# A change to a kernel

A Trainium2 kernel in raw Bass. Each change is traced through the code before it is run; then its result is given, and at the end why.

## The inputs

The reference program's inputs, by name, type and shape:

~~~text
L0_attn_hidden_states: float32 [8, 256, 256]
L0_attn_Wq: float32 [2048, 256]
L0_attn_bq: float32 [2048]
L0_attn_Wk: float32 [512, 256]
L0_attn_bk: float32 [512]
L0_attn_Wv: float32 [512, 256]
L0_attn_bv: float32 [512]
L0_attn_Wo: float32 [256, 2048]
L0_ffn_router_w: float32 [16, 256]
L0_ffn_expert_bias: float32 [16]
L0_ffn_gate_proj: float32 [16, 256, 224]
L0_ffn_up_proj: float32 [16, 256, 224]
L0_ffn_down_proj: float32 [16, 224, 256]
L0_c: float32 [8, 256]
L0_wmod: float32 [256, 1536]
~~~

## The kernel

This version passes the check below. Parts that the changes do not touch are left out, as marked.

~~~python
from contextlib import ExitStack
import concourse.bass as bass
from concourse import mybir
P = 128
F32 = mybir.dt.float32
F32R = mybir.dt.float32r
BF16 = mybir.dt.bfloat16
I32 = mybir.dt.int32
U32 = mybir.dt.uint32
ALU = mybir.AluOpType
ACT = mybir.ActivationFunctionType
AX_X = mybir.AxisListType.X
B, S, HID = 8, 256, 256
H, KVH, D = 16, 4, 128
GROUPS = H // KVH
KT = HID // P
TOK = B * S
CH = TOK // P
PAIRS = B // 2
PC = CH // PAIRS
PT = PC * P
E, TOPK, FF = 16, 4, 224
FH = FF // 2
LN_EPS, NORM_EPS = 1e-5, 1e-6
TILES = (TOK * TOPK + E * (P - 1)) // P
TILES += -TILES % 4
SLOTS = TILES * P
W2 = HID + 2
XR = 4
RING = 4
ROUTING_AT = 153 * 1024
STAGE = 512
def constants():
    import numpy as np
    eye = np.eye(P)
    iota = np.tile(np.arange(E), (P, 1))
    low = np.tile((np.arange(E)[None, :] < np.arange(E)[:, None]).reshape(1, E * E), (P, 1))
    before = np.arange(P)[:, None] < np.arange(P)[None, :]
    tiles = np.tile(np.arange(TILES), (P, 1))
    return np.concatenate([eye, iota, low, before, np.ones((P, P)), tiles], axis=1).astype(np.float32)
C_EYE, C_IOTA, C_LOW, C_TRI, C_TILE, C_END = 0, P, P + E, P + E + E * E, 3 * P + E + E * E, 3 * P + E + E * E + TILES
def adaln_block(nc, x_in, wqT, wkvT, woT, bqT, bkv, routerT, ebias, w_gu, w_down, cT, wmod, consts, out):
    mod_rows = nc.dram_tensor("mod_rows", (B, 4 * HID), F32).ap()
    x1_dram = nc.dram_tensor("x1_dram", (TOK, HID), F32).ap()
    xs_dram = nc.dram_tensor("xs_dram", (SLOTS, HID), F32).ap()
    ys_dram = nc.dram_tensor("ys_dram", (SLOTS, HID), F32).ap()
    with ExitStack() as ctx:
        keep = lambda name, shape, dt=F32: ctx.enter_context(nc.sbuf_tensor(name, shape, dt))
        ps_q = ctx.enter_context(nc.psum_tensor("ps_q", [P, 2, 512], F32))
        ps_d = ctx.enter_context(nc.psum_tensor("ps_d", [P, PC, 512], F32))
        ps_m = ctx.enter_context(nc.psum_tensor("ps_m", [P, 2, 512], F32))
# ... lines 52 to 63 left out
        rr = keep("rr", [P, 2, 2])
        rn = keep("rn", [P, 2, 2])
        with ExitStack() as attn:
            sb = lambda name, shape, dt=F32: attn.enter_context(nc.sbuf_tensor(name, shape, dt))
# ... lines 68 to 74 left out
            kvwo_hi, kvwo_lo = (sb(n, [P, 2, 2, 2, W2], F32R) for n in ("kvwo_hi", "kvwo_lo"))
            ks_hi, ks_lo = (sb(n, [P, 2, KVH, 2], F32R) for n in ("ks_hi", "ks_lo"))
            sq_hi, sq_lo = (sb(n, [P, 2, PT], F32R) for n in ("sq_hi", "sq_lo"))
# ... lines 78 to 80 left out
            acc = sb("acc", [P, PC, HID])
# ... lines 82 to 100 left out
        with ExitStack() as ffn:
            sb = lambda name, shape, dt=F32: ffn.enter_context(nc.sbuf_tensor(name, shape, dt))
# ... lines 103 to 112 left out
        with ExitStack() as route:
            sb = lambda name, shape, dt=F32: route.enter_context(nc.sbuf_tensor(name, shape, dt))
# ... lines 115 to 132 left out
        with ExitStack() as combine:
            sb = lambda name, shape, dt=F32: combine.enter_context(nc.sbuf_tensor(name, shape, dt))
# ... lines 135 to 138 left out
        s = {n: ctx.enter_context(nc.semaphore(n)) for n in (
# ... lines 140 to 144 left out
            "q_ready", "sq_f", "sq_hi", "sq_lo", "d_ready", "rn_step", "acc_done", "d3_scaled", "acc3_done",
            "x1_step", "x1_made", "h2_n", "h2_step",
            "cst_in", "h2_turned", "h2T_made", "logits", "route_step", "exp_done", "mask_made", "counted",
            "slots_made", "tiles_made", "scattered",
            "gu_in", "dn_in", "gw_hi", "gw_lo", *(f"xt_in{r}" for r in range(XR)), "x_turned", "xT_hi", "xT_lo", "gu_done", "silu_done", "mid_done",
            "m_turned", "mT_hi", "mT_lo", "down_done", "y_made", "y_out0", "y_out1",
            "lg_made", "gap_made", *(f"{n}{r}" for n in ("gathered", "x1_back", "o_out") for r in range(RING)), "gb_in", "sum_step", "o_made")}
        JOBS = 30
        job_T = lambda j, k: j * JOBS + (4 + k)
        job_KV = lambda j, c, v: j * JOBS + (6 + 2 * c + 2 * (c // 3) + v)
        job_kvT = lambda j, b: j * JOBS + (12 + 4 * b)
        job_ks = lambda j, b: j * JOBS + (13 + 4 * b)
        job_fold = lambda j, hp, b: j * JOBS + (18 + 2 * hp + b)
        bank = lambda n: ps_m[:, n % 2, :]
        HIS = 20
        hi_kvT = lambda j, b: j * HIS + 2 * b
        hi_ks = lambda j, b: j * HIS + (2 * b + 1)
        hi_fold = lambda j, hp, b: j * HIS + (4 + 2 * hp + b)
        carried = [0]
        def wait_from(eng, semaphore, value):
            if not (isinstance(value, int) and value == 0):
                eng.wait_ge(semaphore, value)
        def wait_apart(eng, semaphore, value):
            eng.wait_ge(semaphore, value)
            col = slice(carried[0] % 8, carried[0] % 8 + 1)
            carried[0] += 1
            if eng.engine == nc.vector.engine:
                eng.memset(carry_v[:, col], 0.0)
            else:
                eng.tensor_tensor(carry_g[:, col], half[:, 0:1], half[:, 0:1], ALU.add)
        def over_pairs(eng, body):
            body(0, False, True)
            with eng.Fori(1, PAIRS - 1) as j:
                body(j, True, True)
            body(PAIRS - 1, True, False)
        ALL_HEADS = 2 * H * PAIRS
        def over_tiles(eng, step):
            for t in range(4):
                step(t, t % XR, "LGX" + "A" * (t >= 1) + "D" * (t >= 2))
            with eng.Fori(1, TILES // XR - 1) as m:
                for n in range(XR):
                    step(m * XR + n, n, "LGXAD")
            for t in range(TILES - XR, TILES + 2):
                step(t, t % XR, "L" * (t + XR - 1 < TILES) + "X" * (t + 1 < TILES) + "G" * (t < TILES) + "A" * (t <= TILES) + "D")
        block = ctx.enter_context(nc.Block())
        @block.sync
        def _(sp):
            def load_x(j, arrived):
                sp.dma_start(x_sb[:, PC * j:PC * (j + 1), :],
                             x_in[PT * j:PT * (j + 1), :].rearrange("(c p) n -> p c n", p=P)).then_inc(arrived, 16)
# ... lines 195 to 223 left out
            def x1_rows(j):
# ... lines 225 to 227 left out
                else:
                    sp.wait_ge(s["x1_made"], j * PC)
                sp.dma_start(ga_rows, of_pair(0, HID)).then_inc(s["ga_in"], 16)
                if isinstance(j, int):
# ... lines 232 to 234 left out
                sp.dma_start(rows[:].rearrange("p b m n -> p b (m n)"), of_pair(HID, 3 * HID)).then_inc(s["rows_in"], 16)
                sp.wait_ge(s["x1_made"], j * PC + PC)
                sp.dma_start(x1_dram[bass.ds(j * PT, PT), :].rearrange("(c p) n -> p c n", p=P),
                             x_sb[:, bass.ds(j * PC, PC), :]).then_inc(s["x1_out"], 16)
# ... lines 239 to 244 left out
            def load_expert(e):
                sp.dma_start(gu_raw[:], w_gu[bass.ds(e, 1), :, :].rearrange("a (k p) n -> p (a k) n", p=P)).then_inc(s["gu_in"], 16)
                sp.dma_start(dn_raw[:], w_down[bass.ds(e, 1), :, :].rearrange("a (k p) n -> p (a k) n", p=FH)).then_inc(s["dn_in"], 16)
# ... lines 248 to 252 left out
            def load_tile(n, place):
                sp.dma_start(xt[:, place, :], xs_dram[bass.ds(n * P, P), :]).then_inc(s[f"xt_in{place}"], 16)
            def step(t, par, what):
                if "L" in what:
                    wait_from(sp, s["x_turned"], t)
                    load_tile(t + XR - 1, (par + XR - 1) % XR)
                if "D" in what:
                    sp.wait_ge(s["y_made"], t - 1)
                    sp.dma_start(ys_dram[bass.ds((t - 2) * P, P), :], y_sb[:, par % 2, :]).then_inc(s[f"y_out{par % 2}"], 16)
# ... lines 262 to 267 left out
            def store_chunk(c):
                sp.wait_ge(s["o_made"], c + 1)
                sp.dma_start(out[c * P:(c + 1) * P, :], o_sb[:, c % RING, :]).then_inc(s[f"o_out{c % RING}"], 16)
# ... lines 271 to 282 left out
        def _(pe):
            def product(dst, l_hi, l_lo, r_hi, r_lo, first, last):
                pe.matmul(dst, l_hi, r_hi, start=first, stop=False)
                pe.matmul(dst, l_hi, r_lo, start=False, stop=False)
                return pe.matmul(dst, l_lo, r_hi, start=False, stop=last)
            def modulation():
# ... lines 289 to 295 left out
                for n in range(2):
                    pe.wait_ge(s["misc_done"], n + 1)
                    for m in range(2):
                        for k in range(KT):
# ... lines 300 to 302 left out
            def T(j):
                pe.wait_ge(s["xn_ready"], j * PC + PC)
                for k in range(KT):
                    pe.wait_ge(s["misc_done"], job_T(j, k) - 1)
                    for c in range(PC):
                        last = pe.transpose(bank(k)[:, c * P:(c + 1) * P], xn[:, c, k * P:(k + 1) * P], ident[:])
                    last.then_inc(s["misc_ready"], 1)
            def KV(j, c):
                pe.wait_ge(s["hT_lo"], j * KT + KT)
                for v in range(2):
                    pe.wait_ge(s["misc_done"], job_KV(j, c, v) - 1)
                    tok = slice(c * P, (c + 1) * P)
                    for k in range(KT):
                        last = product(bank(v), hT_hi[:, k, tok], hT_lo[:, k, tok], wkv_hi[:, k, v, :], wkv_lo[:, k, v, :],
                                       k == 0, k == KT - 1)
                    last.then_inc(s["misc_ready"], 1)
            def state(j, b):
                pe.wait_ge(s["sk_lo"], j * PC + 2 * (b + 1))
                pe.wait_ge(s["v_lo"], j * PC + 2 * (b + 1))
                pe.wait_ge(s["misc_done"], job_kvT(j, b) - 1)
                for g in range(KVH):
                    gd = slice(g * D, (g + 1) * D)
                    for n in range(2):
                        c = 2 * b + n
                        last = product(bank(0)[:, gd], v_hi[:, c, gd], v_lo[:, c, gd], sk_hi[:, c, gd], sk_lo[:, c, gd],
                                       n == 0, n == 1)
                last.then_inc(s["misc_ready"], 1)
                pe.wait_ge(s["ksum_in"], j * 2 + (b + 1))
                pe.wait_ge(s["misc_done"], job_ks(j, b) - 1)
                for g in range(KVH):
                    last = pe.matmul(bank(1)[:, 2 * g:2 * g + 2], key_sums[:, b, g * D:(g + 1) * D], ones_f[:], start=True, stop=True)
                last.then_inc(s["misc_ready"], 1)
            def fold(j, hp, b):
                pe.wait_ge(s["misc_done"], job_fold(j, hp, b) - 1)
                gd = slice((hp // 2) * D, (hp // 2 + 1) * D)
                w_hi, w_lo = (w[:, 2 * hp:2 * hp + 2, :].rearrange("p h n -> p (h n)") for w in (wo_hi, wo_lo))
                product(bank(b), kvT_hi[:, b, gd], kvT_lo[:, b, gd], w_hi, w_lo, True, True).then_inc(s["misc_ready"], 1)
            def Q(j, h):
                wait_from(pe, s["sq_f"], j * H + (h - 1 if h >= 2 else 0))
                hd = slice(h * D, (h + 1) * D)
                for k in range(KT):
                    last = product(ps_q[:, h % 2, :], wq_hi[:, k, hd], wq_lo[:, k, hd], hT_hi[:, k, :], hT_lo[:, k, :],
                                   k == 0, k == KT - 1)
                last.then_inc(s["q_ready"], 1)
            def heads_out(j, h):
                pe.wait_ge(s["sq_lo"], j * H + (h + 1))
                for b in range(2):
                    pe.wait_ge(s["misc_done"], job_fold(j, h // 2, b) + 1)
                    wait_from(pe, s["acc_done"], j * (3 * H) + (3 * (h - 1) + 2 + b if h else 0))
                    if b == 1:
                        wait_from(pe, s["d3_scaled"], j * H + h)
                    r_hi, r_lo = (r[:, (h // 2) % 2, b, h % 2, :] for r in (kvwo_hi, kvwo_lo))
                    for c in (2 * b, 2 * b + 1):
                        tok = slice(c * P, (c + 1) * P)
                        last = product(ps_d[:, c, 0:W2], sq_hi[:, h % 2, tok], sq_lo[:, h % 2, tok], r_hi, r_lo, True, True)
                    last.then_inc(s["d_ready"], 1)
            def pair(j, before, after):
                pe.wait_ge(s["wst_lo"], 4)
                for b in range(2):
                    fold(j, 0, b)
                for h in range(H):
                    if h + 2 < H:
                        pe.wait_ge(s["wst_lo"], 4 * ((h + 2) // 4) + 4)
                        Q(j, h + 2)
                    if h // 2 + 1 < H // 2:
                        fold(j, h // 2 + 1, h % 2)
                    if after and h == H - 3:
                        T(j + 1)
                    heads_out(j, h)
                    if after and h == H - 2:
                        KV(j + 1, 0)
                if after:
                    prepare(j + 1)
            def prepare(j):
                KV(j, 1)
                KV(j, 2)
                state(j, 0)
                KV(j, 3)
                pe.wait_ge(s["wst_lo"], 2)
                Q(j, 0)
                Q(j, 1)
                state(j, 1)
# ... lines 385 to 395 left out
            def turn(c):
                if c >= PC:
                    pe.wait_ge(s["h2T_made"], c - PC + 1)
                for k in range(KT):
                    last = pe.transpose(ps_d[:, c % PC, k * P:(k + 1) * P], x_sb[:, c, k * P:(k + 1) * P], ident[:])
                last.then_inc(s["h2_turned"], 1)
            def logits(c):
                pe.wait_ge(s["h2T_made"], c + 1)
                if c >= 2:
                    pe.wait_ge(s["lg_made"], c - 1)
                for k in range(KT):
                    last = pe.matmul(ps_q[:, c % 2, 0:E], h2T[:, c % 2, k, :], router_sb[:, k, :], start=(k == 0), stop=(k == KT - 1))
                last.then_inc(s["logits"], 1)
# ... lines 409 to 463 left out
        def _(act):
            def copy_hi(dst, src):
                return act.activation(dst, src, ACT.Copy)
            def T(j, first=False):
                for k in range(KT):
                    act.wait_ge(s["misc_done"], job_T(j, k) + 1)
                    if not first:
                        act.wait_ge(s["q_ready"], j * H)
                    copy_hi(hT_hi[:, k, :], vf[:, k, :]).then_inc(s["hT_hi"], 1)
            def KV(j, c, first=False):
                act.wait_ge(s["misc_done"], job_KV(j, c, 0) + 1)
                wait_from(act, s["sk_f"], j * PC + c)
                act.activation(ke[:], kt[:, c % 2, :], ACT.Relu, scale=-1.0).then_inc(s["k_neg"], 1)
                act.wait_ge(s["k_neg"], j * PC + (c + 1))
                act.activation(ke[:], ke[:], ACT.Exp, scale=-1.0).then_inc(s["k_act"], 1)
                act.wait_ge(s["misc_done"], job_KV(j, c, 1) + 1)
                if not first:
                    act.wait_ge(s["misc_ready"], j * JOBS + (18 - JOBS))
                copy_hi(v_hi[:, c, :], vf[:, c % 2, :]).then_inc(s["v_hi"], 1)
                act.wait_ge(s["sk_f"], j * PC + (c + 1))
                copy_hi(sk_hi[:, c, :], kt[:, c % 2, :]).then_inc(s["sk_hi"], 1)
            def state(j, b):
                act.wait_ge(s["misc_ready"], job_kvT(j, b) + 1)
                copy_hi(kvT_hi[:, b, :], bank(0)).then_inc(s["misc_hi"], 1)
                act.wait_ge(s["misc_ready"], job_ks(j, b) + 1)
                copy_hi(ks_hi[:, b, :, :].rearrange("p g n -> p (g n)"), bank(1)[:, 0:2 * KVH]).then_inc(s["misc_hi"], 1)
            def fold(j, hp, b):
                act.wait_ge(s["misc_ready"], job_fold(j, hp, b) + 1)
                wait_from(act, s["d_ready"], j * (2 * H) + (4 * hp - 4 if hp >= 2 else 0))
                copy_hi(kvwo_hi[:, hp % 2, b, :, 0:HID], bank(b).rearrange("p (h n) -> p h n", h=2)).then_inc(s["misc_hi"], 1)
            def elu(j, h):
                act.wait_ge(s["q_ready"], j * H + (h + 1))
                wait_from(act, s["sq_lo"], j * H + (h - 1 if h >= 2 else 0))
                act.activation(qe[:, h % 2, :], ps_q[:, h % 2, :], ACT.Relu, bias=nbq_sb[:, h:h + 1], scale=-1.0).then_inc(s["q_neg"], 1)
                act.wait_ge(s["q_neg"], j * H + (h + 1))
                act.activation(qe[:, h % 2, :], qe[:, h % 2, :], ACT.Exp, scale=-1.0).then_inc(s["q_exp"], 1)
            def hi(j, h):
                act.wait_ge(s["sq_f"], j * H + (h + 1))
                wait_from(act, s["d_ready"], j * (2 * H) + (2 * h - 2 if h >= 2 else 0))
                copy_hi(sq_hi[:, h % 2, :], qe[:, h % 2, :]).then_inc(s["sq_hi"], 1)
            def pair(j, before, after):
                for b in range(2):
                    fold(j, 0, b)
                hi(j, 0)
                for h in range(H):
                    if h + 1 < H:
                        hi(j, h + 1)
                    if h >= 1:
                        scale3(j, h - 1)
                    if h + 2 < H:
                        elu(j, h + 2)
                    if h // 2 + 1 < H // 2:
                        fold(j, h // 2 + 1, h % 2)
                    if after and h == H - 3:
                        T(j + 1)
                    if after and h == H - 2:
                        KV(j + 1, 0)
                scale3(j, H - 1)
                if after:
                    prepare(j + 1)
            def scale3(j, h):
                act.wait_ge(s["rn_step"], j * (4 * H) + (4 * h + 4))
                if h == 0:
                    wait_from(act, s["x1_made"], j * PC)
                elif h >= 3:
                    act.wait_ge(s["acc3_done"], j * (H - 1) + (h - 2))
                act.activation(acc[:, 3, :] if h == 0 else d3[:, h % 2, :], ps_d[:, 3, 0:HID], ACT.Copy,
                               scale=rn[:, 1, 1:2]).then_inc(s["d3_scaled"], 1)
            def prepare(j, first=False):
                KV(j, 1, first)
                KV(j, 2, first)
                state(j, 0)
                KV(j, 3, first)
                elu(j, 0)
                elu(j, 1)
                state(j, 1)
            act.wait_ge(s["mod_in"], 96)
            act.wait_ge(s["bias_in"], 32)
            act.activation(nbq_sb[:], bq_sb[:], ACT.Copy, scale=-1.0).then_inc(s["nbq"], 1)
            act.wait_ge(s["nbq"], 1)
            act.activation(cs[:, :, 1, :], cs[:, :, 0, :], ACT.Exp, scale=-1.0).then_inc(s["silu_exp"], 1)
            for n in range(4):
                act.wait_ge(s["wkv_in"], 64)
                copy_hi(wkv_hi[:, n % 2, n // 2, :], wkv_raw[n]).then_inc(s["wkv_hi"], 1)
            T(0, first=True)
            KV(0, 0, first=True)
            prepare(0, first=True)
            over_pairs(act, pair)
            for c in range(CH):
                act.wait_ge(s["h2_turned"], c + 1)
                if c >= 2:
                    act.wait_ge(s["logits"], c - 1)
                act.activation(h2T[:, c % 2, :, :].rearrange("p k n -> p (k n)"), ps_d[:, c % PC, 0:HID], ACT.Copy).then_inc(s["h2T_made"], 1)
            act.wait_ge(s["gap_made"], 1)
            act.activation(weight[:], gap[:], ACT.Exp).then_inc(s["exp_done"], 1)
            def split_expert(e):
                act.wait_ge(s["gu_in"], e * 16 + 16)
                copy_hi(gu_hi[:, :, bass.ds(e, 1), :].rearrange("p k a n -> p k (a n)"), gu_raw[:]).then_inc(s["gw_hi"], 1)
                act.wait_ge(s["dn_in"], e * 16 + 16)
                copy_hi(dn_hi[:, :, bass.ds(e, 1), :].rearrange("p k a n -> p k (a n)"), dn_raw[:]).then_inc(s["gw_hi"], 1)
            with act.Fori(0, E) as e:
                split_expert(e)
            def x_hi(n, q):
                act.wait_ge(s["x_turned"], n + 1)
                if not (isinstance(n, int) and n < 2):
                    act.wait_ge(s["gu_done"], n - 1)
                copy_hi(xT_hi[:, q, :, :].rearrange("p k n -> p (k n)"), ps_d[:, q, 0:HID]).then_inc(s["xT_hi"], 1)
            def step(t, par, what):
                par %= 2
# ... lines 573 to 577 left out
                if "A" in what:
                    n, q = t - 1, 1 - par
                    act.wait_ge(s["m_turned"], n + 1)
                    if not (isinstance(n, int) and n < 2):
                        act.wait_ge(s["down_done"], n - 1)
                    copy_hi(mT_hi[:, q, :, :].rearrange("p i n -> p (i n)"), ps_d[0:FH, 2 + q, 0:2 * P]).then_inc(s["mT_hi"], 1)
                if "D" in what:
                    n = t - 2
# ... lines 586 to 592 left out
        def _(dve):
            def split(dst, src, hi):
                return dve.tensor_tensor(dst, src, hi.bitcast(F32), ALU.subtract)
            def silu_c():
                dve.wait_ge(s["silu_exp"], 1)
                dve.tensor_scalar(cs[:, :, 2, :], cs[:, :, 1, :], 1.0, None, ALU.add).then_inc(s["silu_step"], 1)
                dve.wait_ge(s["silu_step"], 1)
                dve.reciprocal(cs[:, :, 3, :], cs[:, :, 2, :]).then_inc(s["silu_step"], 1)
                dve.wait_ge(s["silu_step"], 2)
                dve.tensor_tensor(cs[:, :, 0, :], cs[:, :, 0, :], cs[:, :, 3, :], ALU.mult).then_inc(s["silu_step"], 1)
            def modulation():
                for m, dst in enumerate((sa_col, ca_col)):
                    dve.wait_ge(s["misc_ready"], m + 1)
                    dve.tensor_scalar(dst[:].rearrange("p k b -> p (k b)"), bank(m)[:, 0:KT * B], float(m), None,
                                      ALU.add).then_inc(s["misc_done"], 1)
                dve.wait_ge(s["misc_ready"], 4)
                for n in range(2):
                    dve.tensor_copy(gate_rows[:, 2 * n * HID:(2 * n + 2) * HID], bank(n)[0:B, :]).then_inc(s["misc_done"], 1)
                dve.wait_ge(s["misc_done"], 4)
                step = 0
                tmp = qe[0:B].rearrange("p a n -> p (a n)")
                for m in (0, 3):
                    g, sign, size = gate_rows[:, m * HID:(m + 1) * HID], tmp[:, 0:HID], tmp[:, HID:2 * HID]
                    dve.tensor_scalar(sign, g, 0.0, 2.0, ALU.is_ge, ALU.mult).then_inc(s["gate_step"], 1)
                    dve.scalar_tensor_tensor(size, g, -1.0, g, ALU.mult, ALU.max).then_inc(s["gate_step"], 1)
                    dve.wait_ge(s["gate_step"], step + 2)
                    dve.tensor_scalar(sign, sign, -1.0, None, ALU.add).then_inc(s["gate_step"], 1)
                    dve.wait_ge(s["gate_step"], step + 3)
                    dve.scalar_tensor_tensor(g, size, 0.25, sign, ALU.max, ALU.mult).then_inc(s["gate_step"], 1)
                    step += 4
                    dve.wait_ge(s["gate_step"], step)
                cb = gate_rows[:, 2 * HID:3 * HID]
                dve.tensor_scalar(cb, cb, 1.0, None, ALU.add).then_inc(s["gates"], 1)
            def moments(src, n, step, base):
                for c in range(n):
                    dve.bn_stats(stats[:, c, :], src(c)).then_inc(step, 1)
                wait_apart(dve, step, base + n)
                for c in range(n):
                    dve.bn_aggr(mv[:, c, :], stats[:, c, :]).then_inc(step, 1)
                dve.wait_ge(step, base + 2 * n)
                dve.tensor_scalar(ve[:, 0:n], mv[:, 0:n, 1], LN_EPS, None, ALU.add).then_inc(step, 1)
            def ln1_moments(j):
                dve.wait_ge(s["x_in0"], 16)
                if not (isinstance(j, int) and j == 0):
                    dve.wait_ge(s["x_in"], 16 * (PAIRS - 1))
                moments(lambda c: x_sb[:, bass.ds(j * PC + c, 1), :], PC, s["ln1_step"], j * (2 * PC + 1))
            def ln1_rows(j):
                dve.wait_ge(s["ln1_rstd"], j + 1)
                for c in range(PC):
                    dve.tensor_scalar(xn[:, c:c + 1, :], x_sb[:, bass.ds(j * PC + c, 1), :], mv[:, c, 0:1], rstd[:, c:c + 1],
                                      ALU.subtract, ALU.mult).then_inc(s["xn_ready"], 1)
            def T_turned(j):
                for k in range(KT):
                    dve.wait_ge(s["misc_ready"], job_T(j, k) + 1)
                    for b in range(2):
                        col = bass.ds(j * 2 + b, 1)
                        tok = slice(b * S, (b + 1) * S)
                        last = dve.tensor_scalar(vf[:, k, tok], bank(k)[:, tok], ca_col[:, k, col], sa_col[:, k, col], ALU.mult, ALU.add)
                    last.then_inc(s["misc_done"], 1)
            def T_lo(j):
                for k in range(KT):
                    dve.wait_ge(s["hT_hi"], j * KT + (k + 1))
                    split(hT_lo[:, k, :], vf[:, k, :], hT_hi[:, k, :]).then_inc(s["hT_lo"], 1)
            def KV(j, c):
                for v, dst in enumerate((kt, vf)):
                    if c == 2 and v == 0:
                        dve.wait_ge(s["ksum_in"], j * 2 + 1)
                    dve.wait_ge(s["misc_ready"], job_KV(j, c, v) + 1)
                    if v == 1 and c >= 2 and not (isinstance(j, int) and j == 0):
                        dve.wait_ge(s["v_lo"], j * PC + (c - 1))
                    dve.tensor_tensor(dst[:, c % 2, :], bank(v), bkv_sb[:, v, :], ALU.add).then_inc(s["misc_done"], 1)
                dve.wait_ge(s["k_act"], j * PC + (c + 1))
                dve.scalar_tensor_tensor(kt[:, c % 2, :], kt[:, c % 2, :], 1.0, ke[:], ALU.add, ALU.max).then_inc(s["sk_f"], 1)
                if isinstance(j, int) and j == 0:
                    dve.wait_ge(s["v_hi"], j * PC + (c + 1))
                    split(v_lo[:, c, :], vf[:, c % 2, :], v_hi[:, c, :]).then_inc(s["v_lo"], 1)
                dve.wait_ge(s["sk_hi"], j * PC + (c + 1))
                split(sk_lo[:, c, :], kt[:, c % 2, :], sk_hi[:, c, :]).then_inc(s["sk_lo"], 1)
            def state(j, b):
                dve.wait_ge(s["misc_hi"], hi_kvT(j, b) + 1)
                split(kvT_lo[:, b, :], bank(0), kvT_hi[:, b, :]).then_inc(s["misc_done"], 1)
                dve.wait_ge(s["misc_hi"], hi_ks(j, b) + 1)
                split(ks_lo[:, b, :, :].rearrange("p g n -> p (g n)"), bank(1)[:, 0:2 * KVH],
                      ks_hi[:, b, :, :].rearrange("p g n -> p (g n)")).then_inc(s["misc_done"], 1)
                dve.wait_ge(s["misc_done"], job_ks(j, b) + 1)
            def fold(j, hp, b):
                dve.wait_ge(s["misc_hi"], hi_fold(j, hp, b) + 1)
                for src, dst in ((ks_hi, kvwo_hi), (ks_lo, kvwo_lo)):
                    dve.tensor_copy(dst[:, hp % 2, b, :, HID:W2], src[:, b, hp // 2:hp // 2 + 1, :].broadcast_to([P, 2, 2]))
                split(kvwo_lo[:, hp % 2, b, :, 0:HID], bank(b).rearrange("p (h n) -> p h n", h=2),
                      kvwo_hi[:, hp % 2, b, :, 0:HID]).then_inc(s["misc_done"], 1)
            def elu(j, h):
                dve.wait_ge(s["q_exp"], j * H + (h + 1))
                dve.scalar_tensor_tensor(qe[:, h % 2, :], ps_q[:, h % 2, :], bq1_sb[:, h:h + 1], qe[:, h % 2, :], ALU.add, ALU.max
                                         ).then_inc(s["sq_f"], 1)
            def heads_out(j, h):
                for b in range(2):
                    dve.wait_ge(s["d_ready"], j * (2 * H) + (2 * h + b + 1))
                    n = 4 * h + 2 * b
                    dve.tensor_scalar(rr[:, b, :], ps_d[:, 2 * b:2 * b + 2, HID], NORM_EPS, None, ALU.add).then_inc(s["rn_step"], 1)
                    dve.wait_ge(s["rn_step"], j * (4 * H) + (n + 1))
                    dve.reciprocal(rn[:, b, :], rr[:, b, :]).then_inc(s["rn_step"], 1)
                    dve.wait_ge(s["rn_step"], j * (4 * H) + (n + 2))
                    for i in range(2 - b):
                        c = 2 * b + i
                        if h == 0:
                            wait_from(dve, s["x1_made"], j * PC)
                            dve.tensor_scalar(acc[:, c, :], ps_d[:, c, 0:HID], rn[:, b, i:i + 1], None, ALU.mult).then_inc(s["acc_done"], 1)
                        else:
                            dve.wait_ge(s["acc_done"], j * (3 * H) + (3 * (h - 1) + c + 1))
                            dve.scalar_tensor_tensor(acc[:, c, :], ps_d[:, c, 0:HID], rn[:, b, i:i + 1], acc[:, c, :],
                                                     ALU.mult, ALU.add).then_inc(s["acc_done"], 1)
            def ln2_moments(j):
                dve.wait_ge(s["x1_made"], j * PC + PC)
                moments(lambda c: x_sb[:, bass.ds(j * PC + c, 1), :], PC, s["ln2_step"], j * (2 * PC + 1))
            def ln2_rows(j):
                dve.wait_ge(s["ln2_rstd"], j + 1)
                dve.wait_ge(s["x1_out"], j * 16 + 16)
                for c in range(PC):
                    x = x_sb[:, bass.ds(j * PC + c, 1), :]
                    dve.tensor_scalar(x, x, mv[:, c, 0:1], rstd[:, c:c + 1], ALU.subtract, ALU.mult).then_inc(s["h2_n"], 1)
            def pair(j, before, after):
                for b in range(2):
                    fold(j, 0, b)
                for h in range(H):
                    if h + 2 < H:
                        elu(j, h + 2)
                    if h // 2 + 1 < H // 2:
                        fold(j, h // 2 + 1, h % 2)
                    if after and h == H - 3:
                        T_turned(j + 1)
                    heads_out(j, h)
                    if before and h == 1:
                        ln2_moments(j - 1)
                    if before and h == 3:
                        ln2_rows(j - 1)
                    if after and h == H - 6:
                        ln1_moments(j + 1)
                    if after and h == H - 4:
                        ln1_rows(j + 1)
                    if after and h == H - 3:
                        T_lo(j + 1)
                    if after and h == H - 2:
                        KV(j + 1, 0)
                if after:
                    prepare(j + 1)
                else:
                    ln2_moments(j)
                    ln2_rows(j)
            def prepare(j):
                KV(j, 1)
                KV(j, 2)
                state(j, 0)
                KV(j, 3)
                elu(j, 0)
                elu(j, 1)
                state(j, 1)
            dve.memset(ones_f[:], 1.0).then_inc(s["ones_made"], 1)
            silu_c()
            ln1_moments(0)
            modulation()
            dve.wait_ge(s["misc_ready"], 4)
            ln1_rows(0)
            for n in range(4):
                dve.wait_ge(s["wkv_hi"], n + 1)
                split(wkv_lo[:, n % 2, n // 2, :], wkv_raw[n], wkv_hi[:, n % 2, n // 2, :]).then_inc(s["wkv_lo"], 1)
            T_turned(0)
            T_lo(0)
            dve.wait_ge(s["bias_in"], 32)
            dve.tensor_scalar(bq1_sb[:], bq_sb[:], 1.0, None, ALU.add).then_inc(s["bq1"], 1)
            KV(0, 0)
            dve.wait_ge(s["bq1"], 1)
            prepare(0)
            over_pairs(dve, pair)
            steps_done = [0]
            def then(ins):
                ins.then_inc(s["route_step"], 1)
                steps_done[0] += 1
                dve.wait_ge(s["route_step"], steps_done[0])
            iota_row, tile_row = cst[:, C_IOTA:C_IOTA + E], cst[0:1, C_TILE:C_TILE + TILES]
# ... lines 773 to 779 left out
            for c in range(CH):
                dve.wait_ge(s["logits"], c + 1)
                dve.tensor_tensor(lg[:, c, :], ps_q[:, c % 2, 0:E], ebias_sb[:], ALU.add).then_inc(s["lg_made"], 1)
            dve.wait_ge(s["lg_made"], CH)
            for c in range(CH):
# ... lines 785 to 816 left out
            then(dve.tensor_reduce(tsum[:], tcmp[:], AX_X, ALU.add))
            dve.tensor_scalar(tile_e[:], tsum[:], -1.0, None, ALU.add).then_inc(s["tiles_made"], 1)
            dve.wait_ge(s["tiles_made"], 1)
            def split_expert(e):
                dve.wait_ge(s["gw_hi"], e * 2 + 1)
                split(gu_lo[:, :, bass.ds(e, 1), :].rearrange("p k a n -> p k (a n)"), gu_raw[:],
                      gu_hi[:, :, bass.ds(e, 1), :].rearrange("p k a n -> p k (a n)")).then_inc(s["gw_lo"], 1)
                dve.wait_ge(s["gw_hi"], e * 2 + 2)
                split(dn_lo[:, :, bass.ds(e, 1), :].rearrange("p k a n -> p k (a n)"), dn_raw[:],
                      dn_hi[:, :, bass.ds(e, 1), :].rearrange("p k a n -> p k (a n)")).then_inc(s["gw_lo"], 1)
            with dve.Fori(0, E) as e:
                split_expert(e)
            def x_lo(n, q):
                dve.wait_ge(s["xT_hi"], n + 1)
                split(xT_lo[:, q, :, :].rearrange("p k n -> p (k n)"), ps_d[:, q, 0:HID],
                      xT_hi[:, q, :, :].rearrange("p k n -> p (k n)")).then_inc(s["xT_lo"], 1)
            def step(t, par, what):
# ... lines 834 to 836 left out
                if "G" in what:
                    dve.wait_ge(s["silu_done"], t + 1)
                    if not (isinstance(t, int) and t < 2):
                        dve.wait_ge(s["m_turned"], t - 1)
                    dve.tensor_tensor(mid[:, par, :], silu[:, par, :], ps_q[:, par, FF:2 * FF], ALU.mult).then_inc(s["mid_done"], 1)
                if "A" in what:
                    n, q = t - 1, 1 - par
# ... lines 844 to 849 left out
            for c in range(CH):
# ... lines 851 to 858 left out
                dve.wait_ge(s[f"x1_back{r}"], 16 * (c // RING + 1))
                dve.tensor_tensor(o, o, x1_sb[:, r, :], ALU.add).then_inc(s["o_made"], 1)
        @block.gpsimd
        def _(pool):
            def inverse_root(n, counter):
                pool.tensor_tensor(rstd[:, 0:n], ve[:, 0:n], half[:, 0:n], ALU.pow).then_inc(counter, 1)
# ... lines 865 to 869 left out
            def split_piece(n):
                pool.wait_ge(s[f"wst_in{n % 2}"], 16 * (n // 2 + 1))
                quad, m = n // 4, n % 4
                if m < 2:
                    hi, lo = (w[:, m, quad * STAGE:(quad + 1) * STAGE] for w in (wq_hi, wq_lo))
                else:
                    hi, lo = (w[:, 4 * quad + 2 * m - 4:4 * quad + 2 * m - 2, :].rearrange("p h n -> p (h n)") for w in (wo_hi, wo_lo))
                pool.tensor_copy(hi, wst[:, n % 2, :]).then_inc(s["wst_hi"], 1)
                pool.wait_ge(s["wst_hi"], n + 1)
                pool.tensor_tensor(lo, wst[:, n % 2, :], hi.bitcast(F32), ALU.subtract).then_inc(s["wst_lo"], 1)
            def key_sum(j, b):
                pool.wait_ge(s["sk_f"], j * PC + 2 * (b + 1))
                if isinstance(j, int) and j == 0:
                    pool.wait_ge(s["modrow_out"], 16)
                pool.tensor_tensor(key_sums[:, b, :], kt[:, 0, :], kt[:, 1, :], ALU.add).then_inc(s["ksum_in"], 1)
            def lo(j, h):
                pool.wait_ge(s["sq_hi"], j * H + (h + 1))
                pool.tensor_tensor(sq_lo[:, h % 2, :], qe[:, h % 2, :], sq_hi[:, h % 2, :].bitcast(F32), ALU.subtract).then_inc(s["sq_lo"], 1)
            def add3(j, h):
                pool.wait_ge(s["d3_scaled"], j * H + (h + 1))
                if h >= 2:
                    pool.wait_ge(s["acc3_done"], j * (H - 1) + (h - 1))
                pool.tensor_tensor(acc[:, 3, :], acc[:, 3, :], d3[:, h % 2, :], ALU.add).then_inc(s["acc3_done"], 1)
            def v_lo_of(j, c):
                pool.wait_ge(s["v_hi"], j * PC + (c + 1))
                pool.tensor_tensor(v_lo[:, c, :], vf[:, c % 2, :], v_hi[:, c, :].bitcast(F32), ALU.subtract).then_inc(s["v_lo"], 1)
            def x1(j, c):
                if c == 0:
                    pool.wait_ge(s["ga_in"], j * 16 + 16)
                    pool.wait_ge(s["acc_done"], j * (3 * H) + 3 * H)
                if c == 3:
                    pool.wait_ge(s["acc3_done"], j * (H - 1) + (H - 1))
                x = x_sb[:, bass.ds(j * PC + c, 1), :]
                pool.tensor_tensor(acc[:, c, :], acc[:, c, :], ga_rows[:, c // 2, :], ALU.mult).then_inc(s["x1_step"], 1)
                wait_apart(pool, s["x1_step"], j * PC + (c + 1))
                pool.tensor_tensor(x, acc[:, c:c + 1, :], x, ALU.add).then_inc(s["x1_made"], 1)
            def h2(j, c):
                x = x_sb[:, bass.ds(j * PC + c, 1), :]
                if c == 0:
                    pool.wait_ge(s["rows_in"], j * 16 + 16)
                wait_apart(pool, s["h2_n"], j * PC + (c + 1))
                pool.tensor_tensor(x, x, rows[:, c // 2, 1:2, :], ALU.mult).then_inc(s["h2_step"], 1)
                wait_apart(pool, s["h2_step"], j * (2 * PC) + (2 * c + 1))
                pool.tensor_tensor(x, x, rows[:, c // 2, 0:1, :], ALU.add).then_inc(s["h2_step"], 1)
            def ln2_rstd(j):
                pool.wait_ge(s["ln2_step"], j * (2 * PC + 1) + (2 * PC + 1))
                inverse_root(PC, s["ln2_rstd"])
            def pair(j, before, after):
                lo(j, 0)
                for h in range(H):
                    if h + 1 < H:
                        lo(j, h + 1)
                    if h >= 2:
                        add3(j, h - 1)
                    if not before and h < 8:
                        split_piece(8 + h)
                    if before and h == 1:
                        ln2_rstd(j - 1)
                    if before and 4 <= h < 4 + PC:
                        h2(j - 1, h - 4)
                    if after and h == H - 6:
                        pool.wait_ge(s["ln1_step"], j * (2 * PC + 1) + 2 * (2 * PC + 1))
                        inverse_root(PC, s["ln1_rstd"])
                    if after and h == H - 1:
                        v_lo_of(j + 1, 0)
                add3(j, H - 1)
                if after:
                    v_lo_of(j + 1, 1)
                    key_sum(j + 1, 0)
                    x1(j, 0)
                    v_lo_of(j + 1, 2)
                    x1(j, 1)
                    v_lo_of(j + 1, 3)
                    key_sum(j + 1, 1)
                    for c in (2, 3):
                        x1(j, c)
                else:
                    for c in range(PC):
                        x1(j, c)
                    ln2_rstd(j)
                    for c in range(PC):
                        h2(j, c)
# ... lines 952 to 972 left out
def kernel(**inputs):
# ... lines 974 to 994 left out
    for name, v in laid.items():
        arrays[name] = np.ascontiguousarray(v)
        args.append(nc.dram_tensor(name, v.shape, mybir.dt.from_np(v.dtype), kind="ExternalInput").ap())
    args.append(nc.dram_tensor("out", (TOK, HID), F32, kind="ExternalOutput").ap())
# ... lines 999 to 1002 left out
~~~

## The check

Each version is built for the chip and then run in the instruction-level simulator with its race detector on. The run must end, and the outputs must be finite and agree with the reference within bounds. A version can fail by a data race, a semaphore race, a deadlock, NaN or inf, wrong values, a read of memory that it has not written, or a refusal by the build. The simulator fills memory that was never written with NaN and refuses most reads of bytes that still belong to an earlier tile.

## Change 1, to the kernel above

~~~diff
--- before.py
+++ after.py
@@ -156,6 +156,8 @@
         job_ks = lambda j, b: j * JOBS + (13 + 4 * b)
         job_fold = lambda j, hp, b: j * JOBS + (18 + 2 * hp + b)
         bank = lambda n: ps_m[:, n % 2, :]
+        FOLDS_AT = [[(h // 2 + 1, h % 2)] if h < H - 4 else [] for h in range(H)]
+        FOLDS_AT[H - 4] = [(H // 2 - 1, 0), (H // 2 - 1, 1)]
         HIS = 20
         hi_kvT = lambda j, b: j * HIS + 2 * b
         hi_ks = lambda j, b: j * HIS + (2 * b + 1)
@@ -344,31 +346,31 @@
                     last = product(ps_q[:, h % 2, :], wq_hi[:, k, hd], wq_lo[:, k, hd], hT_hi[:, k, :], hT_lo[:, k, :],
                                    k == 0, k == KT - 1)
                 last.then_inc(s["q_ready"], 1)
-            def heads_out(j, h):
+            def heads_out(j, h, b):
                 pe.wait_ge(s["sq_lo"], j * H + (h + 1))
-                for b in range(2):
-                    pe.wait_ge(s["misc_done"], job_fold(j, h // 2, b) + 1)
-                    wait_from(pe, s["acc_done"], j * (3 * H) + (3 * (h - 1) + 2 + b if h else 0))
-                    if b == 1:
-                        wait_from(pe, s["d3_scaled"], j * H + h)
-                    r_hi, r_lo = (r[:, (h // 2) % 2, b, h % 2, :] for r in (kvwo_hi, kvwo_lo))
-                    for c in (2 * b, 2 * b + 1):
-                        tok = slice(c * P, (c + 1) * P)
-                        last = product(ps_d[:, c, 0:W2], sq_hi[:, h % 2, tok], sq_lo[:, h % 2, tok], r_hi, r_lo, True, True)
-                    last.then_inc(s["d_ready"], 1)
+                pe.wait_ge(s["misc_done"], job_fold(j, h // 2, b) + 1)
+                wait_from(pe, s["acc_done"], j * (3 * H) + (3 * (h - 1) + 2 + b if h else 0))
+                if b == 1:
+                    wait_from(pe, s["d3_scaled"], j * H + h)
+                r_hi, r_lo = (r[:, (h // 2) % 2, b, h % 2, :] for r in (kvwo_hi, kvwo_lo))
+                for c in (2 * b, 2 * b + 1):
+                    tok = slice(c * P, (c + 1) * P)
+                    last = product(ps_d[:, c, 0:W2], sq_hi[:, h % 2, tok], sq_lo[:, h % 2, tok], r_hi, r_lo, True, True)
+                last.then_inc(s["d_ready"], 1)
             def pair(j, before, after):
                 pe.wait_ge(s["wst_lo"], 4)
                 for b in range(2):
                     fold(j, 0, b)
                 for h in range(H):
+                    if after and h == H - 3:
+                        T(j + 1)
+                    heads_out(j, h, 0)
                     if h + 2 < H:
                         pe.wait_ge(s["wst_lo"], 4 * ((h + 2) // 4) + 4)
                         Q(j, h + 2)
-                    if h // 2 + 1 < H // 2:
-                        fold(j, h // 2 + 1, h % 2)
-                    if after and h == H - 3:
-                        T(j + 1)
-                    heads_out(j, h)
+                    heads_out(j, h, 1)
+                    for hp, b in FOLDS_AT[h]:
+                        fold(j, hp, b)
                     if after and h == H - 2:
                         KV(j + 1, 0)
                 if after:
@@ -504,18 +506,17 @@
             def pair(j, before, after):
                 for b in range(2):
                     fold(j, 0, b)
-                hi(j, 0)
                 for h in range(H):
                     if h + 1 < H:
                         hi(j, h + 1)
                     if h >= 1:
                         scale3(j, h - 1)
+                    if after and h == H - 3:
+                        T(j + 1)
                     if h + 2 < H:
                         elu(j, h + 2)
-                    if h // 2 + 1 < H // 2:
-                        fold(j, h // 2 + 1, h % 2)
-                    if after and h == H - 3:
-                        T(j + 1)
+                    for hp, b in FOLDS_AT[h]:
+                        fold(j, hp, b)
                     if after and h == H - 2:
                         KV(j + 1, 0)
                 scale3(j, H - 1)
@@ -536,6 +537,7 @@
                 KV(j, 3, first)
                 elu(j, 0)
                 elu(j, 1)
+                hi(j, 0)
                 state(j, 1)
             act.wait_ge(s["mod_in"], 96)
             act.wait_ge(s["bias_in"], 32)
@@ -653,7 +655,7 @@
                 for k in range(KT):
                     dve.wait_ge(s["hT_hi"], j * KT + (k + 1))
                     split(hT_lo[:, k, :], vf[:, k, :], hT_hi[:, k, :]).then_inc(s["hT_lo"], 1)
-            def KV(j, c):
+            def KV_bias(j, c):
                 for v, dst in enumerate((kt, vf)):
                     if c == 2 and v == 0:
                         dve.wait_ge(s["ksum_in"], j * 2 + 1)
@@ -661,8 +663,10 @@
                     if v == 1 and c >= 2 and not (isinstance(j, int) and j == 0):
                         dve.wait_ge(s["v_lo"], j * PC + (c - 1))
                     dve.tensor_tensor(dst[:, c % 2, :], bank(v), bkv_sb[:, v, :], ALU.add).then_inc(s["misc_done"], 1)
+            def KV_elu(j, c):
                 dve.wait_ge(s["k_act"], j * PC + (c + 1))
                 dve.scalar_tensor_tensor(kt[:, c % 2, :], kt[:, c % 2, :], 1.0, ke[:], ALU.add, ALU.max).then_inc(s["sk_f"], 1)
+            def KV_lo(j, c):
                 if isinstance(j, int) and j == 0:
                     dve.wait_ge(s["v_hi"], j * PC + (c + 1))
                     split(v_lo[:, c, :], vf[:, c % 2, :], v_hi[:, c, :]).then_inc(s["v_lo"], 1)
@@ -685,23 +689,22 @@
                 dve.wait_ge(s["q_exp"], j * H + (h + 1))
                 dve.scalar_tensor_tensor(qe[:, h % 2, :], ps_q[:, h % 2, :], bq1_sb[:, h:h + 1], qe[:, h % 2, :], ALU.add, ALU.max
                                          ).then_inc(s["sq_f"], 1)
-            def heads_out(j, h):
-                for b in range(2):
-                    dve.wait_ge(s["d_ready"], j * (2 * H) + (2 * h + b + 1))
-                    n = 4 * h + 2 * b
-                    dve.tensor_scalar(rr[:, b, :], ps_d[:, 2 * b:2 * b + 2, HID], NORM_EPS, None, ALU.add).then_inc(s["rn_step"], 1)
-                    dve.wait_ge(s["rn_step"], j * (4 * H) + (n + 1))
-                    dve.reciprocal(rn[:, b, :], rr[:, b, :]).then_inc(s["rn_step"], 1)
-                    dve.wait_ge(s["rn_step"], j * (4 * H) + (n + 2))
-                    for i in range(2 - b):
-                        c = 2 * b + i
-                        if h == 0:
-                            wait_from(dve, s["x1_made"], j * PC)
-                            dve.tensor_scalar(acc[:, c, :], ps_d[:, c, 0:HID], rn[:, b, i:i + 1], None, ALU.mult).then_inc(s["acc_done"], 1)
-                        else:
-                            dve.wait_ge(s["acc_done"], j * (3 * H) + (3 * (h - 1) + c + 1))
-                            dve.scalar_tensor_tensor(acc[:, c, :], ps_d[:, c, 0:HID], rn[:, b, i:i + 1], acc[:, c, :],
-                                                     ALU.mult, ALU.add).then_inc(s["acc_done"], 1)
+            def heads_out(j, h, b):
+                dve.wait_ge(s["d_ready"], j * (2 * H) + (2 * h + b + 1))
+                n = 4 * h + 2 * b
+                dve.tensor_scalar(rr[:, b, :], ps_d[:, 2 * b:2 * b + 2, HID], NORM_EPS, None, ALU.add).then_inc(s["rn_step"], 1)
+                dve.wait_ge(s["rn_step"], j * (4 * H) + (n + 1))
+                dve.reciprocal(rn[:, b, :], rr[:, b, :]).then_inc(s["rn_step"], 1)
+                dve.wait_ge(s["rn_step"], j * (4 * H) + (n + 2))
+                for i in range(2 - b):
+                    c = 2 * b + i
+                    if h == 0:
+                        wait_from(dve, s["x1_made"], j * PC)
+                        dve.tensor_scalar(acc[:, c, :], ps_d[:, c, 0:HID], rn[:, b, i:i + 1], None, ALU.mult).then_inc(s["acc_done"], 1)
+                    else:
+                        dve.wait_ge(s["acc_done"], j * (3 * H) + (3 * (h - 1) + c + 1))
+                        dve.scalar_tensor_tensor(acc[:, c, :], ps_d[:, c, 0:HID], rn[:, b, i:i + 1], acc[:, c, :],
+                                                 ALU.mult, ALU.add).then_inc(s["acc_done"], 1)
             def ln2_moments(j):
                 dve.wait_ge(s["x1_made"], j * PC + PC)
                 moments(lambda c: x_sb[:, bass.ds(j * PC + c, 1), :], PC, s["ln2_step"], j * (2 * PC + 1))
@@ -715,36 +718,47 @@
                 for b in range(2):
                     fold(j, 0, b)
                 for h in range(H):
+                    if after and h == H - 3:
+                        T_turned(j + 1)
+                    heads_out(j, h, 0)
+                    if h % 2 == 1 and h != H - 3:
+                        for hp, b in FOLDS_AT[h - 1]:
+                            fold(j, hp, b)
+                    heads_out(j, h, 1)
+                    if after and h == H - 3:
+                        T_lo(j + 1)
                     if h + 2 < H:
                         elu(j, h + 2)
-                    if h // 2 + 1 < H // 2:
-                        fold(j, h // 2 + 1, h % 2)
-                    if after and h == H - 3:
-                        T_turned(j + 1)
-                    heads_out(j, h)
+                    if h % 2 == 1 or h == H - 4:
+                        for hp, b in FOLDS_AT[h]:
+                            fold(j, hp, b)
                     if before and h == 1:
                         ln2_moments(j - 1)
                     if before and h == 3:
                         ln2_rows(j - 1)
-                    if after and h == H - 6:
+                    if after and h == 8:
                         ln1_moments(j + 1)
-                    if after and h == H - 4:
+                    if after and h == 11:
                         ln1_rows(j + 1)
-                    if after and h == H - 3:
-                        T_lo(j + 1)
                     if after and h == H - 2:
-                        KV(j + 1, 0)
+                        KV_bias(j + 1, 0)
+                        KV_elu(j + 1, 0)
                 if after:
                     prepare(j + 1)
                 else:
                     ln2_moments(j)
                     ln2_rows(j)
             def prepare(j):
-                KV(j, 1)
-                KV(j, 2)
+                KV_lo(j, 0)
+                for c in (1, 2):
+                    KV_bias(j, c)
+                    KV_elu(j, c)
+                    KV_lo(j, c)
                 state(j, 0)
-                KV(j, 3)
+                KV_bias(j, 3)
+                KV_elu(j, 3)
                 elu(j, 0)
+                KV_lo(j, 3)
                 elu(j, 1)
                 state(j, 1)
             dve.memset(ones_f[:], 1.0).then_inc(s["ones_made"], 1)
@@ -760,7 +774,8 @@
             T_lo(0)
             dve.wait_ge(s["bias_in"], 32)
             dve.tensor_scalar(bq1_sb[:], bq_sb[:], 1.0, None, ALU.add).then_inc(s["bq1"], 1)
-            KV(0, 0)
+            KV_bias(0, 0)
+            KV_elu(0, 0)
             dve.wait_ge(s["bq1"], 1)
             prepare(0)
             over_pairs(dve, pair)
@@ -927,16 +942,16 @@
                         ln2_rstd(j - 1)
                     if before and 4 <= h < 4 + PC:
                         h2(j - 1, h - 4)
-                    if after and h == H - 6:
+                    if after and h == 9:
                         pool.wait_ge(s["ln1_step"], j * (2 * PC + 1) + 2 * (2 * PC + 1))
                         inverse_root(PC, s["ln1_rstd"])
                     if after and h == H - 1:
                         v_lo_of(j + 1, 0)
                 add3(j, H - 1)
                 if after:
+                    x1(j, 0)
+                    key_sum(j + 1, 0)
                     v_lo_of(j + 1, 1)
-                    key_sum(j + 1, 0)
-                    x1(j, 0)
                     v_lo_of(j + 1, 2)
                     x1(j, 1)
                     v_lo_of(j + 1, 3)
~~~

### Trace

1. Hunks in order.
 - FOLDS_AT: head h=0..11 carries fold (h//2+1, h%2), h=12 carries (7,0) and (7,1), later heads none.
 - PE: `heads_out` is split by b, Q(h+2) sits between the halves, folds go last, T goes first at h=13 (ps_d, ps_q, ps_m, misc_ready, d_ready).
 - ACT `pair`: `hi(j, 0)` is removed, T moves before elu, folds follow the list. ACT `prepare` gains `hi(j, 0)` before state 1 (sq_hi, qe).
 - DVE: KV is cut into KV_bias, KV_elu, KV_lo. `heads_out` is split. Folds are regrouped, ln1 moves to h=8 and 11, and T_turned and T_lo move. `prepare` and startup are rewritten.
 - Pool: the ln1 root moves to h=9, and x1(j,0) and key_sum(j+1,0) go ahead of v_lo_of(j+1,1).

2. Is the job numbering still the issue order? JOBS=30, folds take 18+2hp+b, so 18..33, and T(j+1) takes 34 and 35. PE issues (0,0),(0,1), then one fold per head for h=0..11, ending with (6,1)=31, then 32 and 33 at h=12, then T at h=13. DVE does `if h % 2 == 1 and h != H - 3` with FOLDS_AT[h-1], then FOLDS_AT[h] at odd h or h=12. So h=1 gives (1,0) mid and (1,1) end, h=11 gives (6,0),(6,1), h=12 gives (7,0),(7,1). The exclusion at h=13 stops a second pass over FOLDS_AT[12], and FOLDS_AT[14] is empty at h=15. All 16 occur once, in order. ACT's misc_hi order is the same, 4..19 of HIS=20.

3. Can a bank of ps_m be overwritten early? PE fold(2,0) at the end of h=2 waits misc_done 22-1=21, meaning jobs 0..20, so fold(1,0) (job 20) is done on DVE mid h=1. Fold(7,0), job 32, waits 31, so fold(6,0), DVE mid h=11. Fold(7,1) waits 32, so fold(6,1), DVE end h=11. T(k=0) waits 33 and T(k=1) waits 34, both supplied by DVE at the end of h=12. The reads by ACT and DVE are chained by misc_hi, so one bank never has both at once.

4. Is kvwo ready and free? heads_out(2,0) waits job_fold(1,0)+1, and DVE finishes fold(1,1) at the end of h=1. heads_out(14) needs fold(7), done at h=12. For reuse, ACT fold(7) waits d_ready 24, which is heads 0..11, the last readers of slot 1 being 10 and 11. PE is past them at h=12.

5. Does PE fold read wo before it is split? The wst_lo wait now stands before Q(h+2), mid-iteration, and the fold comes after. Fold(2,0) at h=2 needs quad 1 and the wait is 8; fold(4,0) at h=6 waits 12; fold(6,0) at h=10 waits 16. Pool pieces 8..15 are done in its iterations 0..7, before its new wait at h=9.

6. Do the engines form a cycle in a middle head, h=5? PE heads_out(5,0) needs sq_lo 6 (lo(5) after ACT hi(5) in iteration 4) and acc_done 14. Q(7) needs sq_f 6, elu(5), DVE end of h=3. heads_out(5,1) needs d3_scaled 5, which is scale3(4) in ACT iteration 5. Before it stands hi(6), needing elu(6) at DVE end of h=4 and d_ready 10. DVE elu(6) needs ACT elu(6) in iteration 4, fed by PE Q(6) in iteration 4. ACT elu(7) needs sq_lo 6. ACT fold(3,1) needs PE at the end of h=5, which of ACT iteration 5 needs only scale3(4), already issued. DVE mid fold(3,0) needs ACT iteration 4. Every edge points backward.

7. Does T at h=13 block? ACT T waits `s["q_ready"], j * H` for j+1, so all 16 Q. Q(15) is issued by PE in h=13 after T and heads_out(13,0). That head half needs hi(13), ACT iteration 12, and acc_done, while Q(15) needs sq_f 15, elu(14), DVE end of h=12. T_turned is first in DVE's h=13. ACT has scale3(12) before T, so heads_out(13,1) proceeds. T_lo waits hT_hi, and ACT T precedes ACT elu(15), matching DVE's T_lo before elu(15). hT_hi and hT_lo are written only after Q(15) is complete, so its operands are not overwritten. xn_ready comes from DVE h=11.

8. Could head 14 and 15 stall on KV(j+1,0)? PE issues it after heads_out(14,1), with hT_lo from h=13. DVE bias and elu are at the end of h=14. ACT KV sits in iteration 14 after hi(15) (elu(15), DVE end of h=13) and scale3(13). Its last wait, sk_f, is met by KV_elu before DVE enters h=15. scale3(14) then frees heads_out(15,1).

9. Does the split KV leave kt, vf or ke unsafe? KV_lo(j,0) waits sk_hi and comes before KV_bias(j,2), the next writer of kt[:,0]. KV_bias(2) waits ksum_in j*2+1, and for vf waits v_lo j*4+1. KV_bias(3) waits v_lo j*4+2 and follows KV_lo(1). ke is guarded by ACT's sk_f wait. For j=0, KV_lo(0,0) waits v_hi and does the v split before vf[:,0] is reused; startup runs bias, elu, then `prepare(0)`, so nothing is skipped. v_lo is raised by DVE only in pair 0 and by Pool from v_lo_of(1,0), after all four, so the increments do not mix.

10. New DVE order KV_elu(3), elu(0), KV_lo(3): is elu(0) waiting on KV_lo(3)? ACT elu(0) needs Q(0), which PE issues before state(1); state(1) alone waits sk_lo 4. ACT KV(3) ends on sk_f, given by KV_elu(3). No cycle. ACT `hi(j, 0)` waits sq_f j*16+1 from DVE elu(0) and d_ready j*32, every head of the former pair. That protects sq_hi[:,0], and for j=0 the literal 0 is skipped. It runs once per pair through `prepare`, and lo(j,0) still finds sq_hi j*16+1. elu(2) rewrites qe[:,0] only after sq_lo reaches 1.

11. Pool order: x1(j,0) waits acc_done 48(j+1), all DVE heads, and ga_in, whose load in pairs 1 to 3 follows the former pair's x1_made. DVE KV_bias(2) then gets its ksum_in and v_lo. key_sum(j+1,1) needs sk_f of c=3; v_lo_of(3) needs ACT KV(3). PE state(1) follows. x1_rows is partly left out; its printed ga_in part does not depend on the moved lines.

12. ln1: DVE moments at the end of h=8, Pool root at its h=9, rows at the end of h=11. Pool reaches h=9 through lo(10), needing elu(10), which DVE issues just before the moments. The ln2 users of mv and rstd finish at h=3, and Pool's rstd write follows ln1_step. ln2_rstd at Pool h=1 is fed by DVE end of h=1, which needs lo(1) from Pool iteration 0.

13. ps_d and rn: PE at (h+1,0) waits acc_done 3h+2, so banks 0 and 1 are free. At (h+1,1) it waits 3h+3 and d3_scaled h+1, so bank 3 and `rn[:, 1, 1:2]` are read before DVE can see the next d_ready. The skill page on PSUM makes same-bank access by two engines in the same quadrant at once an error. ACT reads bank 3 only after the reciprocal, when DVE has only bank 2 left. Moved DVE reads of DVE results (KV_lo, T_lo) each stand behind a cross-engine semaphore, which meets the Vector page's warning on same-engine read-after-write.

14. Weighing: no fault follows from the printed lines. The riskiest new access is ACT's early write of sq_hi[:,0] by `hi(j, 0)` in `prepare`, closed by its d_ready wait at j*(2*H); next is the T and Q(15) crossing at h=13, closed in step 7. The left-out startup of Pool and SP carries the remaining risk. The forecast is a pass.

Verdict before the run: it passes the check (chance of passing: 87 in 100).

### Result

The version passed the check.

## Why change 1 passed

A near version deadlocked:

~~~text
DeadlockException: Deadlock detected!
simulate(): machine quiescent with 28 timeline(s) still parked — deadlock:
  core 0 I-112: parked on SemWait { wait: SyncWait { sync_type: semaphore, id: 157, ant_name: Some("x1_made"), wait_mode: sem_ge_imm, wait_value: Some(4), wait_reg: None }, receive_overhead_ns: 0 }
  core 0 I-3781: parked on SemWait { wait: SyncWait { sync_type: semaphore, id: 127, ant_name: Some("misc_done"), wait_mode: sem_ge_imm, wait_value: Some(35), wait_reg: None }, receive_overhead_ns: 4 }
[cut]
~~~

From that version to this one:

~~~diff
--- before.py
+++ after.py
@@ -722,5 +722,5 @@
                         T_turned(j + 1)
                     heads_out(j, h, 0)
-                    if h >= 1 and h % 2 == 1:
+                    if h % 2 == 1 and h != H - 3:
                         for hp, b in FOLDS_AT[h - 1]:
                             fold(j, hp, b)
@@ -730,5 +730,5 @@
                     if h + 2 < H:
                         elu(j, h + 2)
-                    if h % 2 == 1:
+                    if h % 2 == 1 or h == H - 4:
                         for hp, b in FOLDS_AT[h]:
                             fold(j, hp, b)
~~~

The order could most easily have broken at h=13 on VectorE. There `T_turned(j + 1)` comes first and, for pair 0, waits misc_ready 35. PE's T(1) issues that job only after misc_done 33 for k=0, so jobs 0..32, fold(7,0) included, must be done. `if h % 2 == 1 or h == H - 4:` runs fold(7,0) and fold(7,1) at the end of h=12, raising misc_done to 34. `h != H - 3` stops them from running again.

The near version took both only midway through h=13, after `T_turned`. PE stopped at 32 of 33 and VectorE waited for PE's T. The message shows misc_done parked at 35. That fits ScalarE's `job_T(j, k) + 1` for pair 1, k=0. The message names no engine, so this is likely. The wait for x1_made 4 is likely a downstream one, as pair 0 never ends.

The rule comes from the code and the message: each in-order engine must finish the lower-numbered bank jobs that a later job's issue requires before it waits for that later one. Dropping only one of the two condition edits is not run.

On a chip. No chip run of this version is shown, and a pass in the simulator leaves that open.

The trace in hindsight. The forecast was right. Steps 2 and 3 decided it: every fold occurs once, and T's waits of 33 and 34 are "both supplied by DVE at the end of h=12". Step 7 has a false count: "Q(15) needs sq_f 15, elu(14), DVE end of h=12". The wait is `h - 1`, so in pair 0 it is 14, met by elu(13) at the end of h=11; the conclusion stands. Step 11 leaned on the partly left-out `x1_rows`, and step 14 left the startup of Pool and SP open; the pass settles both for the simulator only.

To carry over. When work on a shared, numbered bank queue is regrouped across engines, check that each engine finishes the jobs a later job's issue requires before it waits for that later job, especially where a new kind of job (here T) enters the loop.
